# Expert capacity of the routed MoE lowered from 208 to 128 rows, with all sizes derived from it

A Trainium2 kernel in Tile, reviewed for correctness before it was run.

## The reference

~~~python
import numpy as np
import jax
import jax.numpy as jnp
def _softmax(x, axis=-1):
    return jax.nn.softmax(x, axis=axis)
def _gelu(x):
    return jax.nn.gelu(x, approximate=True)
def _silu(x):
    return jax.nn.silu(x)
def _sigmoid(x):
    return jax.nn.sigmoid(x)
def _layernorm(x, axis=-1, eps=1e-05):
    m = jnp.mean(x, axis=axis, keepdims=True)
    v = jnp.var(x, axis=axis, keepdims=True)
    return (x - m) / jnp.sqrt(v + eps)
def _scatter_add(tgt, idx, src, axis=0):
    return tgt.at[idx].add(src)
def _segment_sum(src, seg, n):
    return jax.ops.segment_sum(src, seg, n)
kernel_name = 'mk_seq_preln_d1_jaxref_r8_71c02e'
def setup_inputs(seed: int=0):
    np.random.seed(seed)
    _w = jnp.asarray
    def _L0_attn_setup():
        import jax, jax.numpy as jnp
        import numpy as np
        N_HEADS = 16
        N_KV_HEADS = 4
        MAX_TIMESCALE = 10000.0
        def rms_norm(x):
            var = jnp.mean(jnp.square(x.astype(jnp.float32)), axis=-1, keepdims=True)
            return (x * jax.lax.rsqrt(var + 1e-06)).astype(x.dtype)
        def rotate_half(x):
            x1, x2 = jnp.split(x, 2, axis=-1)
            return jnp.concatenate([-x2, x1], axis=-1)
        def sine_table(features, length):
            fraction = jnp.arange(0, features, 2, dtype=jnp.float32) / features
            inv_freq = 1.0 / MAX_TIMESCALE ** fraction
            sinusoid = jnp.arange(length, dtype=jnp.float32)[:, None] * inv_freq[None, :]
            sinusoid = jnp.concatenate([sinusoid, sinusoid], axis=-1)
            return (jnp.sin(sinusoid), jnp.cos(sinusoid))
        key = jax.random.key(seed)
        ks = jax.random.split(key, 5)
        B, T, C = (2, 128, 256)
        N, K = (N_HEADS, N_KV_HEADS)
        H = C // N
        init_std = np.sqrt(2.0 / (5.0 * C))
        wang_std = 2.0 / 24 / np.sqrt(N * H)
        x = jax.random.normal(ks[0], (B, T, C), dtype=jnp.float32)
        q_kernel = jax.random.normal(ks[1], (C, N * H), dtype=jnp.float32) * init_std
        k_kernel = jax.random.normal(ks[2], (C, K * H), dtype=jnp.float32) * init_std
        v_kernel = jax.random.normal(ks[3], (C, K * H), dtype=jnp.float32) * init_std
        out_kernel = jax.random.normal(ks[4], (N * H, C), dtype=jnp.float32) * wang_std
        return {'x': x, 'q_kernel': q_kernel, 'k_kernel': k_kernel, 'v_kernel': v_kernel, 'out_kernel': out_kernel}
    _L0_attn_in = _L0_attn_setup()
    def _L0_ffn_setup():
        import jax, jax.numpy as jnp
        import numpy as np
        TOP_K = 4
        key = jax.random.key(seed)
        ks = jax.random.split(key, 8)
        B, S, H = (1, 128, 256)
        E, I = (60, 176)
        I_SH = 704
        s = 0.02
        return {'hidden_states': jax.random.normal(ks[0], (B, S, H), jnp.float32), 'gate_w': jax.random.normal(ks[1], (E, H), jnp.float32) * s, 'shared_gate_w': jax.random.normal(ks[2], (1, H), jnp.float32) * s, 'w13': jax.random.normal(ks[3], (E, 2 * I, H), jnp.float32) * s, 'w2': jax.random.normal(ks[4], (E, H, I), jnp.float32) * s, 'se_gate_up_w': jax.random.normal(ks[5], (2 * I_SH, H), jnp.float32) * s, 'se_down_w': jax.random.normal(ks[6], (H, I_SH), jnp.float32) * s}
    _L0_ffn_in = _L0_ffn_setup()
    _d = {'L0_attn_x': _L0_attn_in['x'], 'L0_attn_q_kernel': _L0_attn_in['q_kernel'], 'L0_attn_k_kernel': _L0_attn_in['k_kernel'], 'L0_attn_v_kernel': _L0_attn_in['v_kernel'], 'L0_attn_out_kernel': _L0_attn_in['out_kernel'], 'L0_ffn_gate_w': _L0_ffn_in['gate_w'], 'L0_ffn_shared_gate_w': _L0_ffn_in['shared_gate_w'], 'L0_ffn_w13': _L0_ffn_in['w13'], 'L0_ffn_w2': _L0_ffn_in['w2'], 'L0_ffn_se_gate_up_w': _L0_ffn_in['se_gate_up_w'], 'L0_ffn_se_down_w': _L0_ffn_in['se_down_w']}
    _x0 = _d['L0_attn_x']
    _d['L0_attn_x'] = jax.random.normal(jax.random.fold_in(jax.random.key(seed), 1), (2, 1024, 256), dtype=_x0.dtype)
    del _x0
    return _d
def reference(L0_attn_x, L0_attn_q_kernel, L0_attn_k_kernel, L0_attn_v_kernel, L0_attn_out_kernel, L0_ffn_gate_w, L0_ffn_shared_gate_w, L0_ffn_w13, L0_ffn_w2, L0_ffn_se_gate_up_w, L0_ffn_se_down_w):
    def _L0_attn_ref(x, q_kernel, k_kernel, v_kernel, out_kernel):
        import jax, jax.numpy as jnp
        import numpy as np
        N_HEADS = 16
        N_KV_HEADS = 4
        MAX_TIMESCALE = 10000.0
        def rms_norm(x):
            var = jnp.mean(jnp.square(x.astype(jnp.float32)), axis=-1, keepdims=True)
            return (x * jax.lax.rsqrt(var + 1e-06)).astype(x.dtype)
        def rotate_half(x):
            x1, x2 = jnp.split(x, 2, axis=-1)
            return jnp.concatenate([-x2, x1], axis=-1)
        def sine_table(features, length):
            fraction = jnp.arange(0, features, 2, dtype=jnp.float32) / features
            inv_freq = 1.0 / MAX_TIMESCALE ** fraction
            sinusoid = jnp.arange(length, dtype=jnp.float32)[:, None] * inv_freq[None, :]
            sinusoid = jnp.concatenate([sinusoid, sinusoid], axis=-1)
            return (jnp.sin(sinusoid), jnp.cos(sinusoid))
        B, T, C = x.shape
        N, K = (N_HEADS, N_KV_HEADS)
        G = N // K
        H = C // N
        q = rms_norm(jnp.dot(x, q_kernel))
        k = rms_norm(jnp.dot(x, k_kernel))
        v = jnp.dot(x, v_kernel)
        q = q.reshape(B, T, K, G, H)
        k = k.reshape(B, T, K, H)
        v = v.reshape(B, T, K, H)
        sin, cos = sine_table(H, T)
        qcos = cos[None, :, None, None, :]
        qsin = sin[None, :, None, None, :]
        kcos = cos[None, :, None, :]
        ksin = sin[None, :, None, :]
        q = (q * qcos + rotate_half(q) * qsin).astype(x.dtype)
        k = (k * kcos + rotate_half(k) * ksin).astype(x.dtype)
        scale = jax.lax.rsqrt(jnp.array(H, dtype=jnp.float32)).astype(q.dtype)
        logits = jnp.einsum('btkgh,bskh->bkgts', q * scale, k)
        probs = jax.nn.softmax(logits.astype(jnp.float32), axis=-1).astype(logits.dtype)
        encoded = jnp.einsum('bkgts,bskh->btkgh', probs, v)
        encoded = encoded.reshape(B, T, N * H)
        return jnp.dot(encoded, out_kernel)
    def _L0_ffn_ref(hidden_states, gate_w, shared_gate_w, w13, w2, se_gate_up_w, se_down_w):
        import jax, jax.numpy as jnp
        import numpy as np
        TOP_K = 4
        orig_shape = hidden_states.shape
        E, H = gate_w.shape
        I = w2.shape[2]
        x = hidden_states.reshape(-1, H)
        M = x.shape[0]
        gu = x @ se_gate_up_w.T
        I_sh = se_down_w.shape[1]
        shared = jax.nn.silu(gu[:, :I_sh]) * gu[:, I_sh:] @ se_down_w.T
        shared = shared * jax.nn.sigmoid(x @ shared_gate_w.T)
        logits = x @ gate_w.T
        probs = jax.nn.softmax(logits.astype(jnp.float32), axis=-1)
        weights, sel = jax.lax.top_k(probs, TOP_K)
        cw = jnp.zeros((M, E), jnp.float32).at[jnp.arange(M)[:, None], sel].add(weights)
        def step(acc, ews):
            w13_e, w2_e, cw_e = ews
            gu_e = x @ w13_e.T
            h = jax.nn.silu(gu_e[:, :I]) * gu_e[:, I:]
            return (acc + cw_e[:, None] * (h @ w2_e.T), None)
        sparse, _ = jax.lax.scan(step, jnp.zeros((M, H), jnp.float32), (w13, w2, cw.T))
        return (shared + sparse).reshape(orig_shape)
    x = L0_attn_x
    x = x + _L0_attn_ref(_layernorm(x, axis=-1), L0_attn_q_kernel, L0_attn_k_kernel, L0_attn_v_kernel, L0_attn_out_kernel)
    x = x + _L0_ffn_ref(_layernorm(x, axis=-1), L0_ffn_gate_w, L0_ffn_shared_gate_w, L0_ffn_w13, L0_ffn_w2, L0_ffn_se_gate_up_w, L0_ffn_se_down_w)
    return x
_drawn_inputs = setup_inputs
def setup_inputs(seed=0):
    import zlib
    import numpy as np
    out = dict(_drawn_inputs(seed))
    spreads = {}
    factors = {'L0_attn_q_kernel': 8.0,
     'L0_attn_k_kernel': 8.0,
     'L0_attn_v_kernel': 8.0,
     'L0_attn_out_kernel': 8.0,
     'L0_ffn_gate_w': 8.0,
     'L0_ffn_shared_gate_w': 8.0,
     'L0_ffn_w13': 8.0,
     'L0_ffn_w2': 8.0,
     'L0_ffn_se_gate_up_w': 3.997,
     'L0_ffn_se_down_w': 4.004}
    for name, (base, spread) in spreads.items():
        noise = np.random.default_rng([zlib.crc32(name.encode()), seed]).standard_normal(out[name].shape)
        drawn = base * np.exp(spread * noise) if base else spread * noise
        out[name] = jnp.asarray(drawn.astype(out[name].dtype))
    for name, factor in factors.items():
        out[name] = (out[name] * factor).astype(out[name].dtype)
    return out
~~~

## The kernel before

This version passed the check below.

~~~python
from contextlib import ExitStack, contextmanager
import concourse.bass as bass
import concourse.tile as tile
from concourse import mybir
from concourse.masks import make_identity
from concourse._compat import with_exitstack
F32 = mybir.dt.float32
BF16 = mybir.dt.bfloat16
I32 = mybir.dt.int32
AF = mybir.ActivationFunctionType
ALU = mybir.AluOpType
AX = mybir.AxisListType
PSUM = bass.MemoryType.PSUM
P = 128
B, T, C = 2, 1024, 256
NT = B * T // P
TPB = T // P
NH, NKV, H = 16, 4, 16
G = NH // NKV
CC = C // P
QB = 512
E, I = 60, 176
ISH = 704
NC2 = -(-ISH // P)
TOPK = 4
IB = I - P
W1C = 2 * P + 64 + IB
LN_EPS = 1e-5
RMS_EPS = 1e-6
FB = 512
RB = 4
CAP = 208
SP = CAP // 2
OB = -(-(NT * P - CAP) // P)
EC = E * CAP
@with_exitstack
def attention_moe_kernel(
    ctx: ExitStack,
    tc: tile.TileContext,
    x: bass.AP,
    wqkv: bass.AP,
    wout: bass.AP,
    wgate: bass.AP,
    wexp: bass.AP,
    ws1: bass.AP,
    ws2: bass.AP,
    rope: bass.AP,
    sel: bass.AP,
    tri: bass.AP,
    out: bass.AP,
):
    nc = tc.nc
    xt = x.flatten_outer_dims().rearrange("(n p) c -> p n c", p=P)
    ot = out.flatten_outer_dims().rearrange("(n p) c -> p n c", p=P)
    const = ctx.enter_context(tc.tile_pool(name="const", bufs=1))
    small = ctx.enter_context(tc.tile_pool(name="small", bufs=4))
    acc = const.tile([P, NT, C], F32, name="acc")
    ident = const.tile([P, P], F32, name="ident")
    make_identity(nc, ident)
    ln_eps = const.tile([P, 1], F32, name="ln_eps")
    nc.vector.memset(ln_eps, LN_EPS)
    rms_eps = const.tile([P, 1], F32, name="rms_eps")
    nc.vector.memset(rms_eps, RMS_EPS)
    wgate_sb = const.tile([P, CC, E + 1], F32, name="wgate_sb")
    wpool = ctx.enter_context(tc.tile_pool(name="wpool", bufs=4))
    tri_sb = const.tile([P, P], F32, name="tri_sb")
    dram = ctx.enter_context(tc.tile_pool(name="dram", bufs=1, space=bass.MemoryType.DRAM))
    xg = dram.tile([EC + E * OB * P, C], F32, name="xg")
    yg = dram.tile([EC, C], F32, name="yg")
    yo = dram.tile([E * OB * P, C], F32, name="yo")
    def row_stats(src, mv, i):
        st = small.tile([P, nc.vector.BN_STATS_DIM], F32, tag="st", name=f"st{i}")
        nc.vector.bn_stats(st, src)
        nc.vector.bn_aggr(mv, st)
    def rstd_of(dst, var, eps, scale, n):
        sd = small.tile([P, n], F32, tag="sd", name="sd")
        nc.scalar.activation(sd, var, AF.Sqrt, bias=eps, scale=scale)
        nc.vector.reciprocal(dst, sd)
    with tc.tile_pool(name="aconst", bufs=1) as ac, tc.tile_pool(
        name="awork", bufs=2
    ) as aw, tc.tile_pool(name="probs", bufs=4) as pp, tc.tile_pool(
        name="ps_misc", bufs=2, space=PSUM
    ) as ps_misc, tc.tile_pool(name="ps_sc", bufs=2, space=PSUM) as ps_sc, tc.tile_pool(
        name="ps_av", bufs=2, space=PSUM
    ) as ps_av:
        for c in range(4):
            n = NT // 4
            nc.sync.dma_start(acc[:, c * n : (c + 1) * n, :], xt[:, c * n : (c + 1) * n, :])
        wqkv_sb = ac.tile([P, CC, NH * H + 2 * NKV * H], F32, name="wqkv_sb")
        nc.scalar.dma_start(wqkv_sb, wqkv.rearrange("(c p) n -> p c n", p=P))
        rope_sb = ac.tile([P, TPB, 2 * H], F32, name="rope_sb")
        nc.scalar.dma_start(rope_sb, rope)
        sel_sb = ac.tile([P, P], F32, name="sel_sb")
        nc.scalar.dma_start(sel_sb, sel)
        nc.scalar.dma_start(wgate_sb, wgate.rearrange("(c p) n -> p c n", p=P))
        nc.scalar.dma_start(tri_sb, tri)
        void = ac.tile([SP, 2, C], F32, name="void")
        nc.gpsimd.memset(void, 0.0)
        for e in range(E):
            rows = xg[e * CAP : (e + 1) * CAP, :].rearrange("(t p) c -> p t c", p=SP)
            nc.sync.dma_start(rows, void)
        wout_sb = ac.tile([P, NKV, C], F32, name="wout_sb")
        nc.gpsimd.memset(wout_sb, 0.0)
        wout_j = wout.rearrange("(g j h) c -> j h g c", g=NKV, j=G)
        for j in range(G):
            nc.scalar.dma_start(wout_sb[32 * j : 32 * j + H, :, :], wout_j[j])
        qpad = [ac.tile([P, NH, 32], F32, name=f"qpad{i}") for i in range(2)]
        kpad = [ac.tile([P, NKV, G, 32], F32, name=f"kpad{i}") for i in range(2)]
        for t in (*qpad, *kpad):
            nc.gpsimd.memset(t, 0.0)
        vaug = ac.tile([P, NT, NKV, 32], F32, name="vaug")
        nc.gpsimd.memset(vaug, 1.0)
        mv = ac.tile([P, NT, 2], F32, name="mv")
        rstd = ac.tile([P, NT], F32, name="rstd")
        ss = ac.tile([P, NT, 2], F32, name="ss")
        rqk = ac.tile([P, NT, 2], F32, name="rqk")
        qk = ac.tile([P, NT, (NH + NKV) * H], F32, name="qk")
        qT = ac.tile([P, NKV, NT * P], F32, name="qT")
        kT = ac.tile([P, NKV, NT * P], F32, name="kT")
        def project(b):
            tiles = range(b * TPB, (b + 1) * TPB)
            of_b = slice(b * TPB, (b + 1) * TPB)
            for i in tiles:
                row_stats(acc[:, i, :], mv[:, i, :], i)
            rstd_of(rstd[:, of_b], mv[:, of_b, 1], ln_eps, 1.0, TPB)
            for i in tiles:
                xn = aw.tile([P, C], F32, tag="xn", name=f"xn{i}")
                nc.vector.tensor_scalar(
                    xn, acc[:, i, :], mv[:, i, 0:1], rstd[:, i : i + 1], ALU.subtract, ALU.mult
                )
                tp = ps_misc.tile([P, CC, P], F32, tag="misc", name=f"xtp{i}")
                for c in range(CC):
                    nc.tensor.transpose(tp[:, c, :], xn[:, c * P : (c + 1) * P], ident)
                xnT = aw.tile([P, CC, P], F32, tag="xnT", name=f"xnT{i}")
                nc.scalar.copy(xnT, tp)
                pq = ps_misc.tile([P, 384], F32, tag="misc", name=f"pq{i}")
                for c in range(CC):
                    nc.tensor.matmul(
                        pq, lhsT=xnT[:, c, :], rhs=wqkv_sb[:, c, :], start=c == 0, stop=c == CC - 1
                    )
                nc.vector.tensor_copy(qk[:, i, :], pq[:, 0:320])
                nc.vector.tensor_copy(
                    vaug[:, i, :, 0:H], pq[:, 320:384].rearrange("p (k h) -> p k h", k=NKV)
                )
                sq = aw.tile([P, 320], F32, tag="sq", name=f"sq{i}")
                nc.scalar.activation(
                    sq[:, 0:256], qk[:, i, 0:256], AF.Square, accum_out=ss[:, i, 0:1]
                )
                nc.scalar.activation(
                    sq[:, 256:320], qk[:, i, 256:320], AF.Square, accum_out=ss[:, i, 1:2]
                )
            for s, n in ((0, NH * H), (1, NKV * H)):
                rstd_of(rqk[:, of_b, s], ss[:, of_b, s], rms_eps, 1.0 / n, TPB)
            for i in tiles:
                qn = aw.tile([P, NH + NKV, H], F32, tag="qn", name=f"qn{i}")
                qnf = qn.rearrange("p n h -> p (n h)")
                nc.vector.tensor_scalar_mul(qnf[:, 0:256], qk[:, i, 0:256], rqk[:, i, 0:1])
                nc.vector.tensor_scalar_mul(qnf[:, 256:320], qk[:, i, 256:320], rqk[:, i, 1:2])
                cs = rope_sb[:, i % TPB, :]
                n = NH + NKV
                hh = H // 2
                t1 = aw.tile([P, n, H], F32, tag="t1", name=f"t1_{i}")
                nc.vector.tensor_tensor(
                    t1, qn, cs[:, None, 0:H].to_broadcast([P, n, H]), ALU.mult
                )
                t2 = aw.tile([P, n, H], F32, tag="t2", name=f"t2_{i}")
                nc.gpsimd.tensor_tensor(
                    t2[:, :, 0:hh],
                    qn[:, :, hh:H],
                    cs[:, None, H : H + hh].to_broadcast([P, n, hh]),
                    ALU.mult,
                )
                nc.gpsimd.tensor_tensor(
                    t2[:, :, hh:H],
                    qn[:, :, 0:hh],
                    cs[:, None, H + hh : 2 * H].to_broadcast([P, n, hh]),
                    ALU.mult,
                )
                qp, kp = qpad[i % 2], kpad[i % 2]
                nc.vector.tensor_add(qp[:, :, 0:H], t1[:, 0:NH, :], t2[:, 0:NH, :])
                nc.vector.tensor_add(
                    kp[:, :, :, 0:H],
                    t1[:, NH:n, None, :].to_broadcast([P, NKV, G, H]),
                    t2[:, NH:n, None, :].to_broadcast([P, NKV, G, H]),
                )
                for src, dst, copy in (
                    (qp.rearrange("p (g j) h -> p g (j h)", g=NKV), qT, nc.scalar.copy),
                    (kp.rearrange("p g j h -> p g (j h)"), kT, nc.vector.tensor_copy),
                ):
                    tp = ps_misc.tile([P, NKV, P], F32, tag="misc", name=f"qtp{i}")
                    for g in range(NKV):
                        nc.tensor.transpose(tp[:, g, :], src[:, g, :], ident)
                    copy(dst[:, :, i * P : (i + 1) * P], tp)
        def attend(b):
            for qb in range(T // QB):
                t0 = b * T + qb * QB
                encT = aw.tile([P, NKV, QB], F32, tag="encT", name=f"encT{b}_{qb}")
                for g in range(NKV):
                    av = ps_av.tile([P, QB], F32, tag="av", name=f"av{b}_{qb}_{g}")
                    def scores(s):
                        s0 = (b * TPB + s) * P
                        es = []
                        for half in range(2):
                            sc = ps_sc.tile([P, 2, QB], F32, tag="sc", name="sc")
                            for jj in range(2):
                                r = 32 * (2 * half + jj)
                                nc.tensor.matmul(
                                    sc[:, jj, :],
                                    lhsT=kT[r : r + H, g, s0 : s0 + P],
                                    rhs=qT[r : r + H, g, t0 : t0 + QB],
                                    start=True,
                                    stop=True,
                                )
                            ex = pp.tile([P, 2, QB], F32, tag="ex", name="ex")
                            nc.scalar.activation(ex, sc, AF.Exp, scale=1.0 / H**0.5)
                            es.append(ex)
                        return es
                    def values(s, es):
                        for j in range(G):
                            nc.tensor.matmul(
                                av[32 * j : 32 * j + 32, :],
                                lhsT=vaug[:, b * TPB + s, g, :],
                                rhs=es[j // 2][:, j % 2, :],
                                start=s == 0,
                                stop=s == TPB - 1,
                            )
                    ahead = scores(0)
                    for s in range(TPB):
                        es = ahead
                        if s + 1 < TPB:
                            ahead = scores(s + 1)
                        values(s, es)
                    raw = aw.tile([P, QB], F32, tag="raw", name="raw")
                    nc.vector.tensor_copy(raw, av)
                    den = ps_misc.tile([P, QB], F32, tag="misc", name="den")
                    nc.tensor.matmul(den, lhsT=sel_sb, rhs=raw, start=True, stop=True)
                    rec = aw.tile([P, QB], F32, tag="rec", name="rec")
                    nc.vector.reciprocal(rec, den)
                    nc.vector.tensor_mul(encT[:, g, :], raw, rec)
                for t in range(QB // P):
                    i = t0 // P + t
                    po = ps_misc.tile([P, C], F32, tag="misc", name=f"po{i}")
                    for g in range(NKV):
                        nc.tensor.matmul(
                            po,
                            lhsT=encT[:, g, t * P : (t + 1) * P],
                            rhs=wout_sb[:, g, :],
                            start=g == 0,
                            stop=g == NKV - 1,
                        )
                    nc.vector.tensor_add(acc[:, i, :], po, acc[:, i, :])
        for b in range(B):
            project(b)
        for b in range(B):
            attend(b)
    fconst = ctx.enter_context(tc.tile_pool(name="fconst", bufs=1))
    x2T = fconst.tile([P, CC, NT * P], F32, name="x2T")
    ws1_sb = fconst.tile([P, CC, 2 * ISH], F32, name="ws1_sb")
    nc.sync.dma_start(ws1_sb, ws1.rearrange("(c p) n -> p c n", p=P))
    ws2_sb = fconst.tile([P, NC2, C], F32, name="ws2_sb")
    nc.sync.dma_start(ws2_sb, ws2.rearrange("(c p) n -> p c n", p=P))
    xs = fconst.tile([P, NT, C], F32, name="xs")
    wk = fconst.tile([P, NT, TOPK], F32, name="wk")
    sg = fconst.tile([P, NT], F32, name="sg")
    at = fconst.tile([P, NT, 8], F32, name="at")
    idx = fconst.tile([P, NT, TOPK], I32, name="idx")
    idr = fconst.tile([P, NT, TOPK], I32, name="idr")
    wkr = fconst.tile([P, NT, TOPK], F32, name="wkr")
    cnt = fconst.tile([P, E], F32, name="cnt")
    nblk = fconst.tile([1, E + 1], I32, name="nblk")
    base = fconst.tile([P, E], F32, name="base")
    base2 = fconst.tile([P, E], F32, name="base2")
    rowno = fconst.tile([P, OB], F32, name="rowno")
    scatters = []
    with tc.tile_pool(name="rconst", bufs=1) as rc, tc.tile_pool(
        name="rwork", bufs=3
    ) as rw, tc.tile_pool(name="ps_r", bufs=2, space=PSUM) as ps_r:
        nc.gpsimd.iota(
            base, [[CAP, E]], base=1, channel_multiplier=0, allow_small_or_imprecise_dtypes=True
        )
        nc.gpsimd.iota(
            base2,
            [[OB * P - CAP, E]],
            base=EC - CAP,
            channel_multiplier=0,
            allow_small_or_imprecise_dtypes=True,
        )
        nc.gpsimd.iota(
            rowno,
            [[P, OB]],
            base=CAP,
            channel_multiplier=1,
            allow_small_or_imprecise_dtypes=True,
        )
        tri_b = rc.tile([P, P], BF16, name="tri_b")
        nc.vector.tensor_copy(tri_b, tri_sb)
        ones_b = rc.tile([P, P], BF16, name="ones_b")
        nc.gpsimd.memset(ones_b, 1.0)
        pad = rc.tile([P, 4, 8 - TOPK], F32, name="pad")
        for f in range(8 - TOPK):
            nc.gpsimd.memset(pad[:, :, f : f + 1], -1.0 - f)
        took = rc.tile([P, NT, E], BF16, name="took")
        before = rc.tile([P, NT + 1, E], BF16, name="before")
        nc.gpsimd.memset(before[:, 0, :], 0.0)
        mv2 = rc.tile([P, NT, 2], F32, name="mv2")
        rstd2 = rc.tile([P, NT], F32, name="rstd2")
        for i in range(NT):
            row_stats(acc[:, i, :], mv2[:, i, :], i)
        rstd_of(rstd2, mv2[:, :, 1], ln_eps, 1.0, NT)
        for n in range(NT // RB):
            tiles = range(n * RB, (n + 1) * RB)
            lg = ps_r.tile([P, RB, 64], F32, tag="lg", name=f"lg{n}")
            for t, i in enumerate(tiles):
                xn = xs[:, i, :]
                nc.vector.tensor_scalar(
                    xn,
                    acc[:, i, :],
                    mv2[:, i, 0:1],
                    rstd2[:, i : i + 1],
                    ALU.subtract,
                    ALU.mult,
                )
                tp = ps_r.tile([P, CC, P], F32, tag="tp2", name=f"tp2_{i}")
                for c in range(CC):
                    nc.tensor.transpose(tp[:, c, :], xn[:, c * P : (c + 1) * P], ident)
                cols = slice(i * P, (i + 1) * P)
                nc.scalar.copy(x2T[:, :, cols], tp)
                for c in range(CC):
                    nc.tensor.matmul(
                        lg[:, t, 0 : E + 1],
                        lhsT=x2T[:, c, cols],
                        rhs=wgate_sb[:, c, :],
                        start=c == 0,
                        stop=c == CC - 1,
                    )
            of_n = slice(n * RB, (n + 1) * RB)
            nc.vector.tensor_copy(sg[:, of_n], lg[:, :, E])
            nmx = small.tile([P, RB], F32, tag="nmx", name=f"nmx{n}")
            nc.vector.tensor_reduce(nmx, lg[:, :, 0:E], AX.X, ALU.max)
            ex = rw.tile([P, RB, E], F32, tag="rex", name=f"rex{n}")
            nc.vector.tensor_tensor(
                ex, lg[:, :, 0:E], nmx[:, :, None].to_broadcast([P, RB, E]), ALU.subtract
            )
            nc.scalar.activation(ex, ex, AF.Exp)
            sm = small.tile([P, RB], F32, tag="sm", name=f"sm{n}")
            nc.vector.tensor_reduce(sm, ex, AX.X, ALU.add)
            nc.vector.reciprocal(sm, sm)
            pr = rw.tile([P, RB, E + 4], F32, tag="pr", name=f"pr{n}")
            nc.vector.tensor_mul(
                pr[:, :, 0:E], ex, sm[:, :, None].to_broadcast([P, RB, E])
            )
            nc.gpsimd.tensor_copy(pr[:, :, E : E + 4], pad)
            top = rw.tile([P, RB, 8], F32, tag="top", name=f"top{n}")
            for t in range(RB):
                nc.vector.max(top[:, t, :], pr[:, t, 0:E])
            nc.vector.tensor_copy(top[:, :, TOPK:8], pad)
            rest = rw.tile([P, RB, E + 4], F32, tag="rest", name=f"rest{n}")
            for t in range(RB):
                nc.vector.match_replace(rest[:, t, :], top[:, t, :], pr[:, t, :], 0.0)
            cw = rw.tile([P, RB, E], F32, tag="cw", name=f"cw{n}")
            nc.vector.tensor_sub(cw, pr[:, :, 0:E], rest[:, :, 0:E])
            mk = rw.tile([P, RB, E], F32, tag="mk", name=f"mk{n}")
            nc.vector.tensor_single_scalar(mk, cw, 0.0, ALU.is_gt)
            nc.gpsimd.tensor_copy(took[:, of_n, :], mk)
            pos = ps_r.tile([P, RB, 64], F32, tag="pos", name=f"pos{n}")
            for t, i in enumerate(tiles):
                nc.gpsimd.tensor_add(before[:, i + 1, :], before[:, i, :], took[:, i, :])
                nc.tensor.matmul(
                    pos[:, t, 0:E], lhsT=tri_b, rhs=took[:, i, :], start=True, stop=False
                )
                nc.tensor.matmul(
                    pos[:, t, 0:E], lhsT=ones_b, rhs=before[:, i, :], start=False, stop=True
                )
            slot = rw.tile([P, RB, E], F32, tag="slot", name=f"slot{n}")
            nc.vector.tensor_tensor(
                slot, pos[:, :, 0:E], base[:, None, :].to_broadcast([P, RB, E]), ALU.add
            )
            more = rw.tile([P, RB, E], F32, tag="more", name=f"more{n}")
            nc.vector.scalar_tensor_tensor(
                more,
                pos[:, :, 0:E],
                CAP - 0.5,
                base2[:, None, :].to_broadcast([P, RB, E]),
                ALU.is_gt,
                ALU.mult,
            )
            nc.vector.tensor_add(slot, slot, more)
            nc.vector.tensor_mul(slot, slot, mk)
            hit = rw.tile([P, E], F32, tag="hit", name=f"hit{n}")
            for t, i in enumerate(tiles):
                nc.vector.max(at[:, i, :], slot[:, t, :])
                for k in range(TOPK):
                    nc.vector.scalar_tensor_tensor(
                        hit,
                        slot[:, t, :],
                        at[:, i, k : k + 1],
                        cw[:, t, :],
                        ALU.is_equal,
                        ALU.mult,
                        accum_out=wk[:, i, k : k + 1],
                    )
            a4 = at[:, of_n, 0:TOPK]
            none = rw.tile([P, RB, TOPK], F32, tag="none", name=f"none{n}")
            nc.vector.tensor_scalar(none, a4, 0.0, 1e6, ALU.is_equal, ALU.mult)
            nc.vector.scalar_tensor_tensor(idx[:, of_n, :], a4, -1.0, none, ALU.add, ALU.add)
            in_1 = rw.tile([P, RB, TOPK], F32, tag="in_1", name=f"in_1_{n}")
            nc.vector.tensor_single_scalar(in_1, a4, EC + 0.5, ALU.is_lt)
            nc.vector.tensor_mul(wkr[:, of_n, :], in_1, wk[:, of_n, :])
            nc.vector.tensor_mul(in_1, in_1, a4)
            nc.vector.tensor_scalar(idr[:, of_n, :], in_1, -1.0, 0.0, ALU.add, ALU.max)
            for i in tiles:
                for k in range(TOPK):
                    s = nc.gpsimd.indirect_dma_start(
                        out=xg[:, :],
                        out_offset=bass.IndirectOffsetOnAxis(ap=idx[:, i, k : k + 1], axis=0),
                        in_=xs[:, i, :],
                        in_offset=None,
                        bounds_check=EC + E * OB * P - 1,
                        oob_is_err=False,
                    )
                    if scatters:
                        tc.declare_no_dep(s.ins, group="scatter", reason="rows of their own")
                    tc.add_to_no_dep_group("scatter", s.ins)
                    scatters.append(s)
        nc.scalar.activation(sg, sg, AF.Sigmoid)
        tot = ps_r.tile([P, E], F32, tag="tot", name="tot")
        nc.tensor.matmul(tot, lhsT=ones_b, rhs=before[:, NT, :], start=True, stop=True)
        nc.vector.tensor_copy(cnt, tot)
        more = rc.tile([1, E, OB], F32, name="more")
        nc.vector.tensor_tensor(
            more,
            cnt[0:1, :, None].to_broadcast([1, E, OB]),
            rowno[0:1, None, :].to_broadcast([1, E, OB]),
            ALU.is_gt,
        )
        over = rc.tile([1, E + 1], F32, name="over")
        nc.vector.tensor_reduce(over[:, 0:E], more, AX.X, ALU.add)
        nc.vector.tensor_reduce(over[:, E : E + 1], over[:, 0:E], AX.X, ALU.max)
        nc.vector.tensor_copy(nblk, over)
    def shared(blocks, sw, ps_sg, ps_so):
        def shared_up(n):
            tok = slice(n * FB, (n + 1) * FB)
            hs = sw.tile([P, NC2, FB], F32, tag="hs", name=f"hs{n}")
            nc.gpsimd.memset(hs[64:P, NC2 - 1, :], 0.0)
            for m in range(NC2):
                last = m == NC2 - 1
                ps = []
                for part in range(1 if last else 2):
                    p = ps_sg.tile([P, FB], F32, tag=f"sg{part}", name=f"sg{n}_{m}_{part}")
                    c0 = (2 * m + part) * P
                    for c in range(CC):
                        nc.tensor.matmul(
                            p,
                            lhsT=ws1_sb[:, c, c0 : c0 + P],
                            rhs=x2T[:, c, tok],
                            start=c == 0,
                            stop=c == CC - 1,
                        )
                    ps.append(p)
                r = 64 if last else P
                nc.scalar.activation(hs[0:r, m, :], ps[0][0:r, :], AF.Silu)
                nc.vector.tensor_mul(
                    hs[0:r, m, :], hs[0:r, m, :], ps[0][64:P, :] if last else ps[1]
                )
            return hs
        def shared_down(n, hs):
            for t in range(FB // P):
                i = n * (FB // P) + t
                po = ps_so.tile([P, C], F32, tag="so", name=f"so{i}")
                for m in range(NC2):
                    nc.tensor.matmul(
                        po,
                        lhsT=hs[:, m, t * P : (t + 1) * P],
                        rhs=ws2_sb[:, m, :],
                        start=m == 0,
                        stop=m == NC2 - 1,
                    )
                nc.vector.scalar_tensor_tensor(
                    acc[:, i, :], po, sg[:, i : i + 1], acc[:, i, :], ALU.mult, ALU.add
                )
        ahead = None
        for n in blocks:
            h = shared_up(n)
            if ahead is not None:
                shared_down(*ahead)
            ahead = (n, h)
        shared_down(*ahead)
    @contextmanager
    def shared_pools():
        with tc.tile_pool(name="swork", bufs=2) as sw, tc.tile_pool(
            name="ps_sg", bufs=2, space=PSUM
        ) as ps_sg, tc.tile_pool(name="ps_so", bufs=2, space=PSUM) as ps_so:
            yield sw, ps_sg, ps_so
    blocks = range(NT * P // FB)
    half = len(blocks) // 2
    with shared_pools() as pools:
        shared(blocks[:half], *pools)
    def up(xT, w, h, n, ps_gu, name):
        ab = ps_gu.tile([P, 2, P * 2], F32, tag="gua", name=f"gua{name}")
        ps = {"ga": ab[:, 0, :], "ua": ab[:, 1, :]}
        ps["gub"] = ps_gu.tile([P, P * 2], F32, tag="gub", name=f"gub{name}")
        for part, c0, m in (("ga", 0, P), ("ua", P, P), ("gub", 2 * P, 64 + IB)):
            for c in range(CC):
                nc.tensor.matmul(
                    ps[part][0:m, 0:n],
                    lhsT=w[:, c * W1C + c0 : c * W1C + c0 + m],
                    rhs=xT[:, c, 0:n],
                    start=c == 0,
                    stop=c == CC - 1,
                )
        nc.scalar.activation(h[:, 0, 0:n], ps["ga"][:, 0:n], AF.Silu)
        nc.vector.tensor_mul(h[:, 0, 0:n], h[:, 0, 0:n], ps["ua"][:, 0:n])
        nc.scalar.activation(h[0:IB, 1, 0:n], ps["gub"][64 : 64 + IB, 0:n], AF.Silu)
        nc.vector.tensor_mul(h[0:IB, 1, 0:n], h[0:IB, 1, 0:n], ps["gub"][0:IB, 0:n])
    hbuf = [fconst.tile([P, 2, CAP], F32, name=f"hbuf{i}") for i in range(3)]
    for h in hbuf:
        nc.gpsimd.memset(h, 0.0)
    with tc.tile_pool(name="ework", bufs=4) as ew, tc.tile_pool(
        name="ps_x", bufs=2, space=PSUM
    ) as ps_x, tc.tile_pool(name="ps_gu", bufs=2, space=PSUM) as ps_gu, tc.tile_pool(
        name="ps_y", bufs=2, space=PSUM
    ) as ps_y:
        def fetch(e):
            w = wpool.tile([P, CC * W1C + 2 * C], F32, tag="w", name=f"w{e}")
            nc.sync.dma_start(w, wexp[e])
            xe = ew.tile([SP, 2, C], F32, tag="xe", name=f"xe{e}")
            nc.sync.dma_start(
                xe, xg[e * CAP : (e + 1) * CAP, :].rearrange("(t p) c -> p t c", p=SP)
            )
            return w, xe
        def turned(e, xe):
            tp = ps_x.tile([P, CC, CAP], F32, tag="tpe", name=f"tpe{e}")
            for t in range(2):
                for c in range(CC):
                    nc.tensor.transpose(
                        tp[:, c, t * SP : (t + 1) * SP],
                        xe[:, t, c * P : (c + 1) * P],
                        ident[0:SP, 0:SP],
                    )
            xT = ew.tile([P, CC, CAP], F32, tag="xT", name=f"xT{e}")
            nc.vector.tensor_copy(xT, tp)
            return xT
        def second(e, w, h):
            po = ps_y.tile([SP, 2, C], F32, tag="ye", name=f"ye{e}")
            ys = ew.tile([SP, 2, C], F32, tag="ys", name=f"ys{e}")
            for t in range(2):
                for k in range(2):
                    nc.tensor.matmul(
                        po[:, t, :],
                        lhsT=h[:, k, t * SP : (t + 1) * SP],
                        rhs=w[:, CC * W1C + k * C : CC * W1C + (k + 1) * C],
                        start=k == 0,
                        stop=k == 1,
                    )
            nc.scalar.copy(ys, po)
            nc.scalar.dma_start(
                yg[e * CAP : (e + 1) * CAP, :].rearrange("(t p) c -> p t c", p=SP), ys
            )
        def over_block(e, j, w):
            r0 = nc.snap((e * OB + j) * P)
            xo = ew.tile([P, C], F32, tag="xo", bufs=1, name="xo")
            nc.sync.dma_start(xo, xg[bass.ds(r0 + EC, P), :])
            ok = small.tile([P, 1], I32, tag="ok", name="ok")
            nc.vector.tensor_tensor(
                ok, rowno[:, bass.ds(j, 1)], cnt[:, bass.ds(e, 1)], ALU.is_lt
            )
            xz = ew.tile([P, C], F32, tag="xz", bufs=1, name="xz")
            nc.gpsimd.memset(xz, 0.0)
            nc.vector.copy_predicated(xz, ok.to_broadcast([P, C]), xo)
            tp = ps_x.tile([P, CC, P], F32, tag="tpe", name="tpe_o")
            for c in range(CC):
                nc.tensor.transpose(tp[:, c, :], xz[:, c * P : (c + 1) * P], ident)
            xT = ew.tile([P, CC, P], F32, tag="xT", name="xT_o")
            nc.scalar.copy(xT, tp)
            h = hbuf[0]
            up(xT, w, h, P, ps_gu, "_o")
            po = ps_y.tile([P, C], F32, tag="ye", name="ye_o")
            for k in range(2):
                nc.tensor.matmul(
                    po,
                    lhsT=h[:, k, 0:P],
                    rhs=w[:, CC * W1C + k * C : CC * W1C + (k + 1) * C],
                    start=k == 0,
                    stop=k == 1,
                )
            ys = ew.tile([P, C], F32, tag="ys", name="ys_o")
            nc.vector.tensor_copy(ys, po)
            nc.sync.dma_start(yo[bass.ds(r0, P), :], ys)
        with tc.manual_schedule(engines={mybir.EngineType.PE}):
            w, xe = fetch(0)
            xT = turned(0, xe)
            ahead = None
            for e in range(E):
                h = hbuf[e % 3]
                up(xT, w, h, CAP, ps_gu, f"{e}")
                behind = (e, w, h)
                if e + 1 < E:
                    w, xe = fetch(e + 1)
                    xT = turned(e + 1, xe)
                if ahead is not None:
                    second(*ahead)
                ahead = behind
            second(*ahead)
        most = nc.values_load(nblk[0:1, E : E + 1], min_val=0, max_val=OB)
        with tc.If(most > 0):
            with tc.For_i(0, E) as e:
                n_e = nc.values_load(nblk[0:1, bass.ds(e, 1)], min_val=0, max_val=OB)
                with tc.If(n_e > 0):
                    w = wpool.tile([P, CC * W1C + 2 * C], F32, tag="w", name="w_o")
                    nc.sync.dma_start(w, wexp[bass.ds(e, 1)].rearrange("o p c -> p (o c)"))
                    with tc.For_i(0, n_e) as j:
                        over_block(e, j, w)
            for i in range(NT):
                a4 = at[:, i, 0:TOPK]
                far = small.tile([P, TOPK], F32, tag="far", name="far")
                nc.vector.tensor_scalar(far, a4, EC + 0.5, 1e6, ALU.is_lt, ALU.mult)
                ido = small.tile([P, TOPK], I32, tag="ido", name="ido")
                nc.vector.scalar_tensor_tensor(ido, a4, -1.0 - EC, far, ALU.add, ALU.add)
                for k in range(TOPK):
                    got = ew.tile([P, C], F32, tag="xz", bufs=1, name="got_o")
                    nc.vector.memset(got, 0.0)
                    nc.gpsimd.indirect_dma_start(
                        out=got,
                        out_offset=None,
                        in_=yo[:, :],
                        in_offset=bass.IndirectOffsetOnAxis(ap=ido[:, k : k + 1], axis=0),
                        bounds_check=E * OB * P - 1,
                        oob_is_err=False,
                    )
                    nc.vector.scalar_tensor_tensor(
                        acc[:, i, :], got, wk[:, i, k : k + 1], acc[:, i, :], ALU.mult, ALU.add
                    )
    with tc.tile_pool(name="gwork", bufs=4) as gw, shared_pools() as pools:
        shared(blocks[half:], *pools)
        for i in range(NT):
            got = gw.tile([P, TOPK, C], F32, tag="got", name=f"got{i}")
            for k in range(TOPK):
                nc.gpsimd.indirect_dma_start(
                    out=got[:, k, :],
                    out_offset=None,
                    in_=yg[:, :],
                    in_offset=bass.IndirectOffsetOnAxis(ap=idr[:, i, k : k + 1], axis=0),
                )
                nc.vector.scalar_tensor_tensor(
                    acc[:, i, :], got[:, k, :], wkr[:, i, k : k + 1], acc[:, i, :],
                    ALU.mult, ALU.add,
                )
            if i % RB == RB - 1:
                of_n = slice(i + 1 - RB, i + 1)
                nc.sync.dma_start(ot[:, of_n, :], acc[:, of_n, :])
def _laid_out(inputs):
    import numpy as np
    a = {k.split("_", 2)[2]: np.asarray(v) for k, v in inputs.items()}
    w13, w2, se13, se2 = a["w13"], a["w2"], a["se_gate_up_w"], a["se_down_w"]
    gate, up = w13[:, :I].transpose(0, 2, 1), w13[:, I:].transpose(0, 2, 1)
    w1 = np.zeros((E, C, W1C), np.float32)
    w1[:, :, 0:P] = gate[:, :, :P]
    w1[:, :, P : 2 * P] = up[:, :, :P]
    w1[:, :, 2 * P : 2 * P + IB] = up[:, :, P:]
    w1[:, :, 2 * P + 64 :] = gate[:, :, P:]
    wexp = np.zeros((E, P, CC * W1C + 2 * C), np.float32)
    for c in range(CC):
        wexp[:, :, c * W1C : (c + 1) * W1C] = w1[:, c * P : (c + 1) * P]
    w2t = w2.transpose(0, 2, 1)
    wexp[:, :, CC * W1C : CC * W1C + C] = w2t[:, :P]
    wexp[:, :IB, CC * W1C + C :] = w2t[:, P:]
    parts = []
    for m in range(NC2):
        of_m = slice(m * P, min((m + 1) * P, ISH))
        parts += [se13[:ISH][of_m], se13[ISH:][of_m]]
    ws1 = np.concatenate(parts).T
    ws2 = np.zeros((NC2 * P, C), np.float32)
    ws2[:ISH] = se2.T
    fraction = np.arange(0, H, 2, dtype=np.float32) / np.float32(H)
    inv_freq = np.float32(1.0) / np.float32(10000.0) ** fraction
    angle = np.arange(T, dtype=np.float32)[:, None] * inv_freq[None, :]
    sin, cos = np.sin(angle), np.cos(angle)
    rope = np.concatenate([cos, cos, -sin, sin], 1).astype(np.float32)
    m = np.arange(P)
    sel = (m[:, None] == 32 * (m[None, :] // 32) + H).astype(np.float32)
    return {
        "x": a["x"],
        "wqkv": np.concatenate([a["q_kernel"], a["k_kernel"], a["v_kernel"]], 1),
        "wout": a["out_kernel"],
        "wgate": np.concatenate([a["gate_w"], a["shared_gate_w"]]).T,
        "wexp": wexp,
        "ws1": ws1,
        "ws2": ws2,
        "rope": rope.reshape(TPB, P, 2 * H).transpose(1, 0, 2),
        "sel": sel,
        "tri": np.triu(np.ones((P, P), np.float32), 1),
    }
def kernel(**inputs):
    import numpy as np
    import concourse.bacc as bacc
    from concourse.bass_utils import run_bass_kernel_spmd
    nc = bacc.Bacc("TRN2", target_bir_lowering=False, num_devices=1)
    arrays, args = {}, []
    for name, a in _laid_out(inputs).items():
        a = np.ascontiguousarray(a)
        arrays[f"in_{name}_dram"] = a
        args.append(
            nc.dram_tensor(
                f"in_{name}_dram", a.shape, mybir.dt.from_np(a.dtype), kind="ExternalInput"
            ).ap()
        )
    args.append(nc.dram_tensor("out_0_dram", (B, T, C), F32, kind="ExternalOutput").ap())
    with tile.TileContext(nc) as tc:
        attention_moe_kernel(tc, *args)
    r = run_bass_kernel_spmd(nc, [arrays], core_ids=[0])
    return r.results[0]["out_0_dram"]
~~~

## The change

The change lowers the fixed number of rows that each of the 60 experts handles in the unrolled main pass to 128. The main buffers and matmuls shrink to two halves of 64 rows. Tokens beyond an expert's 128 go to its overflow region in `xg`, are worked through in 128-row blocks by the dynamic loops, and are gathered back from `yo` with their routing weights. Layouts, slot numbers and thresholds all follow from `CAP`.

~~~diff
--- before.py
+++ after.py
@@ -28,9 +28,9 @@
 LN_EPS = 1e-5
 RMS_EPS = 1e-6
 FB = 512
 RB = 4
-CAP = 208
+CAP = 128
 SP = CAP // 2
 OB = -(-(NT * P - CAP) // P)
 EC = E * CAP
 @with_exitstack
~~~

## The check

The check is the build for the chip, then a run in the instruction-level simulator with its race detector on. The run must end, and the outputs must be finite and agree with the reference within bounds. The ways it can end:

A. it passes
B. a data race: two accesses to the same memory (SBUF, PSUM or DRAM) that nothing orders, a PSUM bank conflict among them
C. a semaphore race: a wait that different increments can meet, or an increment or clear that is not ordered with a wait and can change what the wait sees
D. deadlock or hang: instructions wait on each other for ever, whether the build finds the cycle, the simulator stops, or the run times out
E. NaN or inf turns up in an output or on the way
F. wrong values: finite, but they differ from the reference by more than the check allows
G. a read of memory that was never written or still holds another tile's data, or an access out of bounds
H. the build refuses the kernel: no space, an operand or instruction that the hardware rules do not allow, or a check of the builder such as low-precision accumulation
I. the chip stops the program with an error

## The review, before the run

**What the constant changes.** `SP` becomes 64, `EC` becomes 7680 and `OB` stays at ceil(1920/128) = 15. The router places 2048·4 = 8192 assignments and the main region holds 7680. At least 512 assignments therefore overflow whatever the data is. The block under `tc.If(most > 0)` certainly runs, while at 208 (mean load 136.5) it may rarely or never have run. That block needs the tracing.

**Slot arithmetic.** For `pos >= 128`, `slot = pos + 1 + 128e + (EC - 128) + e(1920 - 128)`, which is `EC + 1 + 1920e + (pos - 128)`. `idx` is one less. The largest row is 7680 + 59·1920 + 1919 = 122879, the last row of `xg`. All values are below 2^24, so fp32 is exact. The `CAP - 0.5` and `EC + 0.5` thresholds split the two regions correctly. Scatter rows stay distinct, so the "scatter" no-dep group remains valid.

**Main pass shapes.** `void`, `xe`, `ys` and the `ye` tile are `[64, 2, 256]`, and `(t p)` with p=64 covers 128 rows. `tpe` is 2·128·4 = 1 KiB and `ye` is 2 KiB, each within one bank. The banks are 2+4+2 = 8, as before. The two `t` groups in `ye` run one after the other, so the second start flag clears only bits of a finished group, which the Trainium skill ("PSUM — Partial Sum Buffer") allows. PE order and slot counts are unchanged, so no new slot deadlock appears. SBUF use shrinks.

**`hbuf[0]` in `over_block`.** It is now `[P, 2, 128]`, and `up(xT, w, h, P, ...)` writes columns 0:128, an exact fit. Rows 48:128 of its second half are zero from the memset and never overwritten.

**Overflow counts.** `rowno[p, j] = 128 + 128j + p`, and block j runs when `cnt > 128 + 128j`. `cnt` sums bf16 counts of at most 16 per partition, so it is exact. `n_e` is at most 15. The end of `xg[bass.ds(r0 + EC, P), :]` is at most 115072 + 7680 + 128 = 122880, inside the tensor.

**Unwritten rows: least trusted.** Only the main rows of `xg` are zeroed by `void`. A partly filled overflow block loads NaN rows into `xo`. They are stopped by `nc.vector.copy_predicated(xz, ok.to_broadcast([P, C]), xo)` onto a zeroed `xz`. `ok` is true exactly for rows below the expert's count, all of which were scattered. This selects rather than multiplies, so NaN does not reach the transpose. The remaining risk is a simulator check that objects to the raw NaN in `xo` itself.

**Return of overflow rows.** For overflow slots `ido` is `a4 - 1 - EC`, matching `r0` in `yo`. For main slots it is at least 992319, beyond `E * OB * P - 1 = 115199`, so the gather skips and the zero from `nc.vector.memset(got, 0.0)` stands. Each gathered row lies in a block that the loop wrote. The main gather gives overflow slots weight 0 and row 0 of `yg`, which is written and finite. No token is counted twice or lost.

**Ordering.** All scatters name `xg[:, :]`, so every later read of `xg` follows them. Writes to `yo` in the loops precede gathers that name `yo[:, :]`. `xo`, `xz` and `got` share single slots, so they serialise, and loop back edges are full barriers. `acc` updates in the block are ordered with those of `shared_down` by tracked accesses. Register reads of `nblk` follow `nc.vector.tensor_copy(nblk, over)`.

**Run length.** There are 60 outer trips, about one inner block for each overfull expert, and 64 gathers. That is bounded and modest.

**Numerics.** The overflow path is fp32 and uses the same weights and `up` as the main path; only the summation order into `acc` changes.

Every value and bound closes. What stays open is machinery that may first run here: nested dynamic loops, out-of-bounds skipping on a gather, and masked NaN.

Chances: A 0.68, B 0.05, C 0.02, D 0.04, E 0.08, F 0.05, G 0.05, H 0.02, I 0.01.

Forecast: A

## The result

The version produced NaN or inf.

~~~text
NonfiniteError: xg_78 has 26112 nan elements, 79.6875%
~~~

## Why

**Which access the tool stopped.** The message counts 26112 NaN elements at 79.6875%, so the view it examined holds 26112 / 0.796875 = 32768 elements. That is 128 rows of 256 columns. 26112 / 256 = 102, so the count fits 102 rows of NaN and 26 finite rows.

Two kinds of read of `xg` have that size with `CAP = 128`. One is the main load in `fetch`, `xg[e * CAP : (e + 1) * CAP, :]`. Its rows are all written first, because `nc.sync.dma_start(rows, void)` covers 2·64 = 128 rows for each of the 60 experts.

The other is in `over_block`: `nc.sync.dma_start(xo, xg[bass.ds(r0 + EC, P), :])`. No line zeroes the overflow rows from `EC` on. Only the indirect scatters write there, one whole row per overflowing token.

**How it comes about.**
1. The router makes 2048·4 = 8192 assignments and the main region now holds 60·128 = 7680. At least 512 overflow, so `most` is above zero and the dynamic loops run.
2. The scatters fill an expert's overflow rows from the first one upward, as far as its count goes.
3. `n_e` rounds the overflow up to blocks of 128, and `over_block` loads the whole block. The block in the message has 26 scattered rows, so its expert has a count of 128(j + 1) + 26, which is 154 if j is 0.
4. The other 102 rows were never written. The simulator fills such memory with NaN and reports it under the name `xg_78`.

The guard comes too late: `nc.vector.copy_predicated(xz, ok.to_broadcast([P, C]), xo)` drops those rows only after the load has read them. The message names `xg`, not `xo` or `xz`, which agrees with a stop at the load.

The lines at fault, the unzeroed region and the whole-block load, are older than the change. The change made them run. With `CAP = 208` the check passed. The likely reason is that no expert went above 208, since a block partly filled would have met the same check. No count for that version is shown.

**Repair.** None is shown. One small repair is to zero the overflow rows next to the existing `void` loop, before the scatters (not run):

`for b in range(E * OB): nc.sync.dma_start(xg[EC + b * P : EC + (b + 1) * P, :].rearrange("(t p) c -> p t c", p=SP), void)`

It fits because 2·`SP` equals `P` here. It removes the unwritten read itself rather than masking it, and `xg[:, :]` in the scatters orders them after it. The price is 900 more transfers and 115200 rows of 1 KiB, about 118 MB of writes.

Going back to `CAP = 208` gives the version that passed, but leaves the overflow path with the same unwritten rows.

The slot arithmetic, `hbuf`, the PSUM tiles and the weights have nothing to do with the message.

**Not settled.** Neither the expert nor the block is identified. Nothing after this load is shown to work. In particular, the later gather names `in_=yo[:, :]`, most of which is never written; its in-range indices pick only written rows, but whether the check accepts it is not run.

## On a chip

By the code, probably only the checker objects: the unscattered rows would bring whatever DRAM holds into `xo`, and `copy_predicated` copies only rows below the expert's count onto the zeroed `xz`. No chip run is shown.

## The review in hindsight

The review found the cause and chose another letter. It worked out that the overflow block "certainly runs", wrote that "A partly filled overflow block loads NaN rows into `xo`", and called this the least trusted place.

The sentence "This selects rather than multiplies, so NaN does not reach the transpose" holds by the code. What went wrong is the small weight given to the risk named after it: "a simulator check that objects to the raw NaN in `xo` itself". The chances were set as if NaN mattered mainly when it gets past the select. Letter E also covers NaN "on the way", and the load is a read of its own before any select.

Numbers already in the review made the partial block almost certain. It is avoided only if every expert's count is at most 128 or an exact multiple of 128, while 8192 assignments fall on 60 experts.

The code gave a second sign: the main rows are cleared by `void` before `xe` reads them, and the overflow rows, read in the same way, have no such line. The pass at 208 could not vouch for this load, as the review itself said that the path "may rarely or never have run". Forecast E, or G as a neighbour, should have outweighed A.

## What to carry to other kernels

When a capacity or threshold shrinks, count whether a fallback path that was idle must now run, and review that path as new code. For each buffer it loads in whole blocks, compare the rows written with the rows read. A mask applied after the load does not make an unwritten read acceptable to a checker that stops on NaN on the way.
